# A change to a kernel

A Trainium2 kernel in Tile for eight cores. Each change is traced through the code before it is run; then its result is given, and at the end why.

## The reference

~~~python
import numpy as np
import jax
import jax.numpy as jnp
def _softmax(x, axis=-1):
    return jax.nn.softmax(x, axis=axis)
def _gelu(x):
    return jax.nn.gelu(x, approximate=True)
def _silu(x):
    return jax.nn.silu(x)
def _sigmoid(x):
    return jax.nn.sigmoid(x)
def _layernorm(x, axis=-1, eps=1e-05):
    m = jnp.mean(x, axis=axis, keepdims=True)
    v = jnp.var(x, axis=axis, keepdims=True)
    return (x - m) / jnp.sqrt(v + eps)
def _scatter_add(tgt, idx, src, axis=0):
    return tgt.at[idx].add(src)
def _segment_sum(src, seg, n):
    return jax.ops.segment_sum(src, seg, n)
kernel_name = 'mk_seq_preln_d1_jaxref_r4_77cb8c'
def setup_float32(seed: int=0):
    np.random.seed(seed)
    _w = jnp.asarray
    def _L0_attn_setup():
        import jax, jax.numpy as jnp
        import numpy as np
        BLOCK = 64
        EPS = 1e-06
        def _silu(x):
            return x * jax.nn.sigmoid(x)
        key = jax.random.key(0)
        k1, k2, k3, k4 = jax.random.split(key, 4)
        embed_dim, hidden_dim = (512, 512)
        b, n, h = (2, 1024, 16)
        x = jax.random.normal(k1, (b, n, embed_dim), dtype=jnp.float32)
        slope_rate = jax.random.uniform(k2, (h, 1, 1), dtype=jnp.float32, minval=0.01, maxval=1.0)
        W_qkvu = jax.random.normal(k3, (4 * hidden_dim, embed_dim), dtype=jnp.float32) / np.sqrt(embed_dim)
        W_out = jax.random.normal(k4, (embed_dim, hidden_dim), dtype=jnp.float32) / np.sqrt(hidden_dim)
        return {'x': x, 'slope_rate': slope_rate, 'W_qkvu': W_qkvu, 'W_out': W_out}
    _L0_attn_in = _L0_attn_setup()
    def _L0_ffn_setup():
        import jax, jax.numpy as jnp
        import numpy as np
        HIDDEN = 512
        INTER = 1408
        B, S = (2, 512)
        def _ternary(key, shape):
            return jax.random.randint(key, shape, -1, 2).astype(jnp.float32)
        key = jax.random.key(0)
        ks = jax.random.split(key, 7)
        x = jax.random.normal(ks[0], (B, S, HIDDEN), dtype=jnp.float32)
        gate_w = _ternary(ks[1], (INTER, HIDDEN))
        up_w = _ternary(ks[2], (INTER, HIDDEN))
        down_w = _ternary(ks[3], (HIDDEN, INTER))
        gate_s = jax.random.uniform(ks[4], (INTER,), minval=0.01, maxval=0.1, dtype=jnp.float32)
        up_s = jax.random.uniform(ks[5], (INTER,), minval=0.01, maxval=0.1, dtype=jnp.float32)
        down_s = jax.random.uniform(ks[6], (HIDDEN,), minval=0.01, maxval=0.1, dtype=jnp.float32)
        return {'x': x, 'gate_w': gate_w, 'up_w': up_w, 'down_w': down_w, 'gate_s': gate_s, 'up_s': up_s, 'down_s': down_s}
    _L0_ffn_in = _L0_ffn_setup()
    _d = {'L0_attn_x': _L0_attn_in['x'], 'L0_attn_slope_rate': _L0_attn_in['slope_rate'], 'L0_attn_W_qkvu': _L0_attn_in['W_qkvu'], 'L0_attn_W_out': _L0_attn_in['W_out'], 'L0_ffn_gate_w': _L0_ffn_in['gate_w'], 'L0_ffn_up_w': _L0_ffn_in['up_w'], 'L0_ffn_down_w': _L0_ffn_in['down_w'], 'L0_ffn_gate_s': _L0_ffn_in['gate_s'], 'L0_ffn_up_s': _L0_ffn_in['up_s'], 'L0_ffn_down_s': _L0_ffn_in['down_s']}
    _x0 = _d['L0_attn_x']
    _d['L0_attn_x'] = jax.random.normal(jax.random.fold_in(jax.random.key(0), 1), (4, 1024, 512), dtype=_x0.dtype)
    del _x0
    return _d
def reference_float32(L0_attn_x, L0_attn_slope_rate, L0_attn_W_qkvu, L0_attn_W_out, L0_ffn_gate_w, L0_ffn_up_w, L0_ffn_down_w, L0_ffn_gate_s, L0_ffn_up_s, L0_ffn_down_s):
    def _L0_attn_ref(x, slope_rate, W_qkvu, W_out):
        import jax, jax.numpy as jnp
        import numpy as np
        BLOCK = 64
        EPS = 1e-06
        def _silu(x):
            return x * jax.nn.sigmoid(x)
        b, n, embed_dim = x.shape
        h = slope_rate.shape[0]
        hidden_dim = W_qkvu.shape[0] // 4
        d = hidden_dim // h
        NB = n // BLOCK
        qkvu = x @ W_qkvu.T
        q, k, v, u = jnp.split(qkvu, 4, axis=-1)
        def to_heads(t):
            return t.reshape(b, n, h, d).transpose(0, 2, 1, 3)
        q = _silu(to_heads(q))
        k = _silu(to_heads(k))
        v = to_heads(v)
        s = slope_rate
        arr = jnp.arange(1, BLOCK + 1, dtype=x.dtype)
        q_decay = jnp.exp(-s * arr[:, None])
        k_decay = jnp.exp(-s * (BLOCK - arr[:, None]))
        idx = arr[:, None] - arr[None, :]
        diag_decay = jnp.exp(jnp.where(idx >= 0, -s * idx, -jnp.inf))
        block_decay = jnp.exp(-s * BLOCK)
        def blk(t):
            return t.reshape(b, h, NB, BLOCK, d).transpose(2, 0, 1, 3, 4)
        qb, kb, vb = (blk(q), blk(k), blk(v))
        def step(kv, inp):
            qi, ki, vi = inp
            qkv_none_diag = jnp.einsum('bhmd,bhde->bhme', qi * q_decay, kv)
            qk = jnp.einsum('bhmd,bhsd->bhms', qi, ki) * diag_decay
            qkv_diag = jnp.einsum('bhms,bhse->bhme', qk, vi)
            kv_new = block_decay * kv + jnp.einsum('bhsd,bhse->bhde', ki * k_decay, vi)
            return (kv_new, qkv_none_diag + qkv_diag)
        kv0 = jnp.zeros((b, h, d, d), dtype=jnp.float32)
        _, outs = jax.lax.scan(step, kv0, (qb, kb, vb))
        o = outs.transpose(1, 2, 0, 3, 4).reshape(b, h, n, d)
        o = o.transpose(0, 2, 1, 3).reshape(b, n, hidden_dim)
        o = o * jax.lax.rsqrt(jnp.mean(o * o, axis=-1, keepdims=True) + EPS)
        o = u * o
        return o @ W_out.T
    def _L0_ffn_ref(x, gate_w, up_w, down_w, gate_s, up_s, down_s):
        import jax, jax.numpy as jnp
        import numpy as np
        HIDDEN = 512
        INTER = 1408
        B, S = (2, 512)
        def _ternary(key, shape):
            return jax.random.randint(key, shape, -1, 2).astype(jnp.float32)
        b, s, h = x.shape
        xf = x.reshape(b * s, h)
        g = jnp.einsum('th,ih->ti', xf, gate_w) * gate_s
        u = jnp.einsum('th,ih->ti', xf, up_w) * up_s
        hdn = jax.nn.silu(g) * u
        out = jnp.einsum('ti,hi->th', hdn, down_w) * down_s
        return out.reshape(b, s, -1)
    x = L0_attn_x
    x = x + _L0_attn_ref(_layernorm(x, axis=-1), L0_attn_slope_rate, L0_attn_W_qkvu, L0_attn_W_out)
    x = x + _L0_ffn_ref(_layernorm(x, axis=-1), L0_ffn_gate_w, L0_ffn_up_w, L0_ffn_down_w, L0_ffn_gate_s, L0_ffn_up_s, L0_ffn_down_s)
    return x
_drawn_inputs = setup_float32
def setup_float32(seed=0):
    import zlib
    import numpy as np
    out = dict(_drawn_inputs(seed))
    spreads = {}
    factors = {}
    for name, (base, spread) in spreads.items():
        noise = np.random.default_rng([zlib.crc32(name.encode()), seed]).standard_normal(out[name].shape)
        drawn = base * np.exp(spread * noise) if base else spread * noise
        out[name] = jnp.asarray(drawn.astype(out[name].dtype))
    for name, factor in factors.items():
        out[name] = (out[name] * factor).astype(out[name].dtype)
    return out
def setup_inputs():
    return {k: jnp.asarray(v).astype(jnp.bfloat16) for k, v in setup_float32(0).items()}
def reference(**inputs):
    out = reference_float32(**{k: v.astype(jnp.float32) for k, v in inputs.items()})
    return jax.tree.map(lambda v: v.astype(jnp.bfloat16), out)
~~~

## The kernel

This version passes the check below.

~~~python
from contextlib import ExitStack
from concourse import bass, mybir
from concourse.libnrt import PhysicalAddress, logical_to_physical_core_id
from concourse.replica_groups import get_dma_mask_from_physical
BF = mybir.dt.bfloat16
F32 = mybir.dt.float32
ALU = mybir.AluOpType
ACT = mybir.ActivationFunctionType
POOL = mybir.EngineType.Pool
SP = mybir.EngineType.SP
ALL8 = ("core_a", "core_b", "hbm")
ARMS = 256
ENGINES = {mybir.EngineType.PE, mybir.EngineType.Activation, mybir.EngineType.DVE, POOL, SP}
def input_shard_spec():
    return {
        "L0_attn_x": (("core_a", "core_b"), "hbm", None),
        "L0_attn_W_out": (ALL8, None),
        "L0_ffn_gate_w": (None, ("core_b", "hbm")),
        "L0_ffn_up_w": (None, ("core_b", "hbm")),
        "L0_ffn_down_w": (ALL8, None),
        "L0_ffn_down_s": (ALL8,),
    }
def peer_of(arm, rank):
    logical = arm.logical - arm.logical % 8 + rank
    phys = logical_to_physical_core_id(logical, arm.node_id_4)
    return PhysicalAddress.from_phys(phys, arm.node_id_4)
def kernel(tc, ins, outs):
    nc = tc.nc
    out = outs[0]
    x_in = ins["L0_attn_x"]
    slope = ins["L0_attn_slope_rate"]
    wqkvu = ins["L0_attn_W_qkvu"]
    wout = ins["L0_attn_W_out"]
    gw, uw, dw = ins["L0_ffn_gate_w"], ins["L0_ffn_up_w"], ins["L0_ffn_down_w"]
    gs, us, ds_ = ins["L0_ffn_gate_s"], ins["L0_ffn_up_s"], ins["L0_ffn_down_s"]
    with ExitStack() as es:
        cp = es.enter_context(tc.sbuf_pool(name="const", bufs=1))
        wp = es.enter_context(tc.sbuf_pool(name="work", bufs=4))
        pp = es.enter_context(tc.psum_pool(name="pp", bufs=3))
        sp = es.enter_context(tc.psum_pool(name="sp", bufs=4))
        ap = es.enter_context(tc.psum_pool(name="ap", bufs=1))
        def ct(shape, dt, name, tag=None):
            return cp.tile(shape, dt, name=name, tag=tag or name)
        def ps(dt=F32, pool=pp):
            nm = {id(pp): "ps", id(sp): "sc", id(ap): "pa"}[id(pool)]
            return pool.tile([128, 512 if dt == F32 else 1024], dt, name=nm, tag=nm)
        ev1 = ct([128, 8, 512], BF, "ev1")
        ev2 = ct([128, 8, 1664], BF, "ev2")
        ev3 = ct([128, 8, 704], BF, "ev3")
        mine1 = ct([128, 512], BF, "mine1")
        mine2 = ct([128, 1664], BF, "mine2")
        mine3 = ct([128, 704], BF, "mine3")
        sin = ct([128, 128], BF, "sin")
        pieces = [(0, 0, 512), (1, 0, 512), (2, 0, 512), (3, 0, 256), (3, 256, 256)]
        gath = [ct([128, 8, n], BF, f"gath{i}") for i, (_, _, n) in enumerate(pieces)]
        nc.gpsimd.memset(sin[:], 0.0)
        cc = es.enter_context(
            tc.collective(
                replica_groups=[list(range(8))],
                shared_outs=[ev1[:], ev2[:], ev3[:], sin[:]] + [g[:] for g in gath],
                sems=4 + len(pieces),
            )
        )
        s_w1, s_w2, s_w3, s_st, *s_g = cc.sems
        es.enter_context(tc.manual_schedule(engines=ENGINES))
        groups = "R p f -> S p R f"
        nhalf = ct([128, 1], F32, "nhalf")
        nc.vector.memset(nhalf[:], -0.5)
        ones = ct([128, 1], BF, "ones")
        nc.vector.memset(ones[:], 1.0)
        warm = ct([128, 1], F32, "warm")
        nc.scalar.activation(warm[:], nhalf[:], ACT.Exp)
        slb = ct([128, 16], BF, "slb")
        nc.scalar.dma_start(
            slb[:], slope[:, :, :].rearrange("h a b -> (h a b)").partition_broadcast(128)
        )
        xs = ct([128, 4, 512], BF, "xs")
        xv = x_in[0].rearrange("(t p) f -> p t f", p=128)
        wk_n = ct([128, 4, 512], BF, "wk_n")
        wq_n = ct([128, 4, 512], BF, "wq_n")
        qview = wqkvu[0:512, :].rearrange("(m p) f -> p m f", p=128)
        kview = wqkvu[512:1024, :].rearrange("(m p) f -> p m f", p=128)
        for t0, t1 in ((0, 1), (1, 2), (2, 4)):
            nc.sync.dma_start(xs[:, t0:t1, :], xv[:, t0:t1, :])
        for h in range(2):
            nc.scalar.dma_start(wk_n[:, 2 * h : 2 * h + 2, :], kview[:, 2 * h : 2 * h + 2, :])
        vu = ct([128, 512], BF, "vu")
        gu_n = ct([128, 11, 128], BF, "gu_n")
        wo_n = ct([64, 512], BF, "wo_n")
        dw_n = ct([64, 1408], BF, "dw_n")
        gus = ct([22, 128], BF, "gus")
        dsc = ct([64, 1], BF, "dsc")
        for arm in tc.SwitchCoreId([SP], n=ARMS):
            r = arm.logical % 8
            nc.sync.dma_start(vu[:], wqkvu[1024 + r * 128 : 1152 + r * 128, :])
            nc.sync.dma_start(wq_n[:], qview)
            nc.sync.dma_start(gu_n[:], (gw if r < 4 else uw)[:, :].rearrange("(j p) f -> p j f", p=128))
        nc.sync.dma_start(wo_n[:], wout[:, :])
        nc.sync.dma_start(dsc[:], ds_[:].unsqueeze(1))
        nc.sync.dma_start(dw_n[:], dw[:, :])
        nc.sync.dma_start(gus[0:11, :], gs[:].rearrange("(j p) -> j p", p=128))
        nc.sync.dma_start(gus[11:22, :], us[:].rearrange("(j p) -> j p", p=128))
        ident = ct([128, 128], BF, "ident")
        nc.gpsimd.memset(ident[:], 0.0)
        nc.gpsimd.affine_select(
            out=ident[:], in_=ident[:], compare_op=ALU.not_equal, fill=1.0,
            base=0, pattern=[[-1, 128]], channel_multiplier=1,
        )
        idx = ct([128, 128], F32, "idx")
        nc.gpsimd.iota(idx[:], pattern=[[1, 128]], base=0, channel_multiplier=-1,
                       allow_small_or_imprecise_dtypes=True)
        nc.gpsimd.tensor_scalar_max(idx[:], idx[:], 0.0)
        mp1 = ct([128, 128], F32, "mp1")
        nc.gpsimd.iota(mp1[:], pattern=[[1, 128]], base=1, channel_multiplier=0,
                       allow_small_or_imprecise_dtypes=True)
        rem = ct([128, 1], F32, "rem")
        nc.gpsimd.iota(rem[:], pattern=[[1, 1]], base=127, channel_multiplier=-1,
                       allow_small_or_imprecise_dtypes=True)
        coff = ct([128, 4], F32, "coff")
        nc.gpsimd.iota(coff[:], pattern=[[128, 4]], base=0, channel_multiplier=0,
                       allow_small_or_imprecise_dtypes=True)
        arg = ct([128, 1552], F32, "arg")
        dec = ct([128, 16, 128], BF, "dec")
        qdec = ct([128, 4, 128], BF, "qdec")
        nsl = ct([128, 16], F32, "nsl")
        nsp = ct([128, 4], F32, "nsp")
        lamf = ct([128, 16], F32, "lamf")
        lam = lamf[:].rearrange("p (c g) -> p c g", c=4)
        kdec = ct([128, 16], F32, "kdec")
        mask = dec[:]
        nc.vector.tensor_scalar_mul(nsl[:], slb[:], -1.0)
        nslv = nsl[:].rearrange("p (g j) -> p j g", j=4)
        for h in range(8):
            nc.scalar.activation(mask[:, h, :], idx[:], ACT.Exp, scale=nsl[:, h : h + 1])
        def mask_arg(h0, h1):
            nc.gpsimd.tensor_tensor(
                arg[:, (h0 - 8) * 128 : (h1 - 8) * 128].rearrange("p (h m) -> p h m", m=128),
                idx[:].unsqueeze(1).to_broadcast([128, h1 - h0, 128]),
                nsl[:, h0:h1].unsqueeze(2).to_broadcast([128, h1 - h0, 128]), ALU.mult)
        def mask_exp(h0, h1):
            nc.scalar.activation(mask[:, h0:h1, :],
                                 arg[:, (h0 - 8) * 128 : (h1 - 8) * 128].rearrange("p (h m) -> p h m", m=128),
                                 ACT.Exp)
        def mask_tri(h0, h1):
            nc.gpsimd.affine_select(
                out=mask[:, h0:h1, :], in_=mask[:, h0:h1, :], compare_op=ALU.is_ge, fill=0.0,
                base=0, pattern=[[0, h1 - h0], [1, 128]], channel_multiplier=-1,
            )
        def decay_args():
            for j in range(4):
                nc.gpsimd.tensor_copy(nsp[32 * j : 32 * j + 32, :], nslv[32 * j : 32 * j + 32, j, :])
            nc.gpsimd.tensor_tensor(
                arg[:, 1024:1536].rearrange("p (g m) -> p g m", g=4),
                mp1[:].unsqueeze(1).to_broadcast([128, 4, 128]),
                nsp[:].unsqueeze(2).to_broadcast([128, 4, 128]), ALU.mult)
            nc.gpsimd.tensor_tensor(
                arg[:, 1536:1552].rearrange("p (c g) -> p c g", c=4),
                coff[:].unsqueeze(2).to_broadcast([128, 4, 4]),
                nsp[:].unsqueeze(1).to_broadcast([128, 4, 4]), ALU.mult)
        def decay_exps():
            nc.scalar.activation(qdec[:].rearrange("p g m -> p (g m)"), arg[:, 1024:1536], ACT.Exp)
            nc.scalar.activation(lamf[:], arg[:, 1536:1552], ACT.Exp)
            nc.scalar.activation(kdec[:], nsl[:], ACT.Exp, scale=rem[:])
        def evac(eng, dst, src):
            if eng == "v":
                nc.vector.tensor_copy(dst, src)
            else:
                nc.scalar.copy(dst, src)
        def transpose4(src, dst, eng, pool=None):
            p = ps(BF, pool or pp)
            for k in range(4):
                nc.tensor.transpose(
                    p[:, k * 128 : k * 128 + 128], src[:, k * 128 : k * 128 + 128], ident[:]
                )
            evac(eng, dst, p[:, 0:512].rearrange("p (k f) -> p k f", k=4))
        def ln_stats(src):
            st = wp.tile([128, 6], F32, name="st", tag="st")
            mv = wp.tile([128, 2], F32, name="mv", tag="mv")
            rs = wp.tile([128, 1], F32, name="rs", tag="rs")
            nc.vector.bn_stats(st[:], src)
            nc.vector.bn_aggr(mv[:], st[:])
            nc.gpsimd.tensor_scalar_add(rs[:], mv[:, 1:2], 1e-5)
            nc.gpsimd.tensor_tensor(rs[:], rs[:], nhalf[:], ALU.pow)
            return mv, rs
        def ln_apply(src, mv, rs):
            xn = wp.tile([128, 512], BF, name="xn", tag="xn")
            nc.vector.tensor_scalar(xn[:], src, mv[:, 0:1], rs[:], ALU.subtract, ALU.mult)
            return xn
        xT = ct([128, 4, 512], BF, "xT")
        wkT = ct([128, 4, 512], BF, "wkT")
        wqT = ct([128, 4, 512], BF, "wqT")
        msl = [slice(m * 128, m * 128 + 128) for m in range(4)]
        mask_arg(8, 12)
        s1 = [None] * 4
        s1[0] = ln_stats(xs[:, 0, :])
        s1[1] = ln_stats(xs[:, 1, :])
        xn0 = ln_apply(xs[:, 0, :], *s1[0])
        transpose4(wk_n[:, 0, :], wkT[:, :, msl[0]], "s", sp)
        transpose4(wk_n[:, 1, :], wkT[:, :, msl[1]], "s", sp)
        mask_exp(8, 12)
        transpose4(xn0, xT[:, :, msl[0]], "s")
        s1[2] = ln_stats(xs[:, 2, :])
        xn1 = ln_apply(xs[:, 1, :], *s1[1])
        transpose4(wk_n[:, 2, :], wkT[:, :, msl[2]], "s", sp)
        transpose4(wk_n[:, 3, :], wkT[:, :, msl[3]], "s", sp)
        s1[3] = ln_stats(xs[:, 3, :])
        transpose4(xn1, xT[:, :, msl[1]], "v")
        m1 = mine1[:].rearrange("p (k f) -> p k f", k=4)
        transpose4(vu, m1, "s")
        mask_arg(12, 16)
        decay_args()
        inc1 = cc.remote_dma_broadcast_einops(ev1[:], mine1[:], remote_sem=s_w1, repeat=groups)
        cc.wait_inc(s_w1, inc1, acquire=[ev1[:]])
        xn2 = ln_apply(xs[:, 2, :], *s1[2])
        transpose4(xn2, xT[:, :, msl[2]], "v")
        xn3 = ln_apply(xs[:, 3, :], *s1[3])
        for m in range(2):
            transpose4(wq_n[:, m, :], wqT[:, :, msl[m]], "v", sp)
        transpose4(xn3, xT[:, :, msl[3]], "v")
        mask_exp(12, 16)
        decay_exps()
        warm2 = ct([128, 1], F32, "warm2")
        nc.scalar.activation(warm2[:], nhalf[:], ACT.Silu)
        for m in range(2, 4):
            transpose4(wq_n[:, m, :], wqT[:, :, msl[m]], "v", sp)
        for h in range(0, 16, 4):
            mask_tri(h, h + 4)
        kT = ct([128, 4, 512], BF, "kT")
        qT = ct([128, 4, 512], BF, "qT")
        qd = ct([128, 4, 512], BF, "qd")
        uT = ct([128, 4, 512], BF, "uT", "wq_n")
        vN = ct([128, 4, 512], BF, "vN")
        kd = ct([128, 4, 512], BF, "kd")
        def proj(w, dst, g):
            p = ps()
            for k in range(4):
                nc.tensor.matmul(p[:], lhsT=w[:, k, msl[g]], rhs=xT[:, k, :],
                                 start=k == 0, stop=k == 3)
            nc.scalar.activation(dst[:, g, :], p[:], ACT.Silu)
        def qdecay(g):
            nc.gpsimd.tensor_tensor(
                qd[:, g, :].rearrange("p (c m) -> p c m", c=4),
                qT[:, g, :].rearrange("p (c m) -> p c m", c=4),
                qdec[:, g, :].unsqueeze(1).to_broadcast([128, 4, 128]), ALU.mult)
        gusT = ct([128, 22], F32, "gusT")
        dsf = ct([64, 1], F32, "dsf")
        dd = ct([64, 64], BF, "dd")
        def share2():
            p = ps()
            for k in range(4):
                nc.tensor.matmul(p[:, k * 64 : k * 64 + 64], lhsT=wo_n[:, msl[k]],
                                 rhs=ident[0:64, 0:64], start=True, stop=True)
            nc.scalar.copy(mine2[:, 1408:1664], p[:, 0:256])
            for j0, j1 in ((0, 6), (6, 11)):
                p = ps(BF)
                for j in range(j0, j1):
                    nc.tensor.transpose(p[:, (j - j0) * 128 : (j - j0) * 128 + 128],
                                        gu_n[:, j, :], ident[:])
                nc.scalar.copy(mine2[:, j0 * 128 : j1 * 128], p[:, 0 : (j1 - j0) * 128])
            inc2 = cc.remote_dma_broadcast_einops(ev2[:], mine2[:], remote_sem=s_w2, repeat=groups)
            cc.wait_inc(s_w2, inc2, acquire=[ev2[:]])
        def share3():
            p = ps(BF)
            nc.tensor.transpose(p[:, 0:22], gus[:], ident[0:22, 0:22])
            nc.scalar.copy(gusT[:], p[:, 0:22])
            for j0, j1 in ((0, 8), (8, 11)):
                p = ps()
                for j in range(j0, j1):
                    nc.tensor.matmul(p[:, (j - j0) * 64 : (j - j0) * 64 + 64],
                                     lhsT=dw_n[:, j * 128 : j * 128 + 128],
                                     rhs=dd[:], start=True, stop=True)
                nc.scalar.copy(mine3[:, j0 * 64 : j1 * 64], p[:, 0 : (j1 - j0) * 64])
        def send3():
            inc3 = cc.remote_dma_broadcast_einops(ev3[:], mine3[:], remote_sem=s_w3, repeat=groups)
            cc.wait_inc(s_w3, inc3, acquire=[ev3[:]])
        P = [None] * 16
        def scores(g):
            banks = [ps(pool=sp) for _ in range(4)]
            for c in range(4):
                for j in range(4):
                    sl_ = slice(32 * j, 32 * j + 32)
                    nc.tensor.matmul(banks[j][:, msl[c]], lhsT=kT[sl_, g, msl[c]],
                                     rhs=qT[sl_, g, msl[c]], start=True, stop=True)
            for j in range(4):
                pt = cp.tile([128, 4, 128], BF, name="P", tag=f"P{4 * g + j}")
                src = banks[j][:].rearrange("p (c m) -> p c m", c=4)
                if j % 2:
                    raw = wp.tile([128, 4, 128], BF, name="raw", tag="raw", bufs=2)
                    nc.scalar.copy(raw[:], src)
                    src = raw[:]
                nc.vector.tensor_tensor(
                    pt[:], src, mask[:, 4 * g + j, :].unsqueeze(1).to_broadcast([128, 4, 128]),
                    ALU.mult)
                P[4 * g + j] = pt
        def vproj(t):
            p = ps()
            for k in range(4):
                nc.tensor.matmul(p[:], lhsT=xT[:, k, msl[t]], rhs=ev1[:, 0:4, msl[k]],
                                 start=k == 0, stop=k == 3)
            nc.scalar.copy(vN[:, t, :], p[:])
        def kdecay(t):
            p = ps(BF)
            for g in range(4):
                nc.tensor.transpose(p[:, msl[g]], kT[:, g, msl[t]], ident[:])
            nc.vector.tensor_tensor(
                kd[:, t, :].rearrange("p (h d) -> p h d", h=16),
                p[:, 0:512].rearrange("p (h d) -> p h d", h=16),
                kdec[:].unsqueeze(2).to_broadcast([128, 16, 32]), ALU.mult)
        proj(wkT, kT, 0)
        proj(wqT, qT, 0)
        proj(wkT, kT, 1)
        scores(0)
        qdecay(0)
        proj(wqT, qT, 1)
        share2()
        proj(wkT, kT, 2)
        scores(1)
        qdecay(1)
        nc.gpsimd.tensor_copy(dsf[:], dsc[:])
        nc.gpsimd.tensor_scalar_mul(dd[:], ident[0:64, 0:64], dsf[:, 0:1])
        proj(wqT, qT, 2)
        proj(wkT, kT, 3)
        vproj(0)
        scores(2)
        qdecay(2)
        kdecay(0)
        vproj(1)
        kdecay(1)
        vproj(2)
        kdecay(2)
        vproj(3)
        kdecay(3)
        pa = ps(pool=ap)
        L = ct([128, 4, 128], F32, "L")
        fs = ct([128, 128], BF, "fs")
        tmp = ct([128, 128], F32, "tmp")
        nc.gpsimd.memset(L[:, 0, :], 0.0)
        def b3(a):
            return a.rearrange("p (g e) -> p g e", g=4)
        def states(c):
            for g in range(4):
                for j in range(4):
                    h = 4 * g + j
                    nc.tensor.matmul(
                        pa[32 * j : 32 * j + 32, c * 128 + g * 32 : c * 128 + g * 32 + 32],
                        lhsT=kd[:, c, h * 32 : h * 32 + 32], rhs=vN[:, c, h * 32 : h * 32 + 32],
                        start=True, stop=True)
        proj(wqT, qT, 3)
        qdecay(3)
        for c in range(4):
            states(c)
        nc.vector.tensor_copy(L[:, 1, :], pa[:, msl[0]])
        lam1 = lam[:, 1, :].unsqueeze(2).to_broadcast([128, 4, 32])
        for c in range(1, 4):
            nc.vector.tensor_tensor(b3(tmp[:]), b3(L[:, c, :]), lam1, ALU.mult)
            dst = L[:, c + 1, :] if c < 3 else fs[:]
            nc.vector.tensor_tensor(dst, tmp[:], pa[:, msl[c]], ALU.add)
        for arm in tc.SwitchCoreId([POOL], n=ARMS):
            r = arm.logical % 8
            if r % 2 == 0:
                to = peer_of(arm, r + 1)
                cc.remote_dma(sin[:], fs[:], remote_sem=s_st, pid=to.pnc, routing_id=to.rid,
                              dma_engine_mask=get_dma_mask_from_physical(arm.pa.phys, to.phys))
            else:
                cc.wait_inc(s_st, 16, acquire=[sin[:]])
        scores(3)
        def uproj(half, g):
            hs = slice(half * 256, half * 256 + 256)
            p = ps()
            for k in range(4):
                nc.tensor.matmul(p[:, 0:256], lhsT=ev1[:, 4 + g, msl[k]], rhs=xT[:, k, hs],
                                 start=k == 0, stop=k == 3)
            nc.scalar.mul(uT[:, g, hs], p[:, 0:256], 512.0 ** 0.5)
        for g in range(4):
            uproj(0, g)
        share3()
        send3()
        S = ct([128, 4, 128], F32, "S")
        Sb = ct([128, 4, 128], BF, "Sb")
        nc.vector.tensor_tensor(
            S[:].rearrange("p c (g e) -> p c g e", g=4),
            b3(sin[:]).unsqueeze(1).to_broadcast([128, 4, 4, 32]),
            lam.unsqueeze(3).to_broadcast([128, 4, 4, 32]), ALU.mult)
        nc.vector.tensor_tensor(Sb[:], S[:], L[:], ALU.add)
        uo = ct([128, 4, 512], BF, "uo", "wkT")
        osq = ct([128, 4, 512], BF, "osq", "kd")
        x1 = ct([128, 4, 512], F32, "x1")
        x2T = ct([128, 4, 512], BF, "x2T", "wqT")
        po = [ps(pool=sp) for _ in range(4)]
        def av(c):
            for g in range(4):
                for j in range(4):
                    h = 4 * g + j
                    nc.tensor.matmul(po[c][32 * j : 32 * j + 32, msl[g]],
                                     lhsT=vN[:, c, h * 32 : h * 32 + 32], rhs=P[h][:, c, :],
                                     start=g == 0, stop=False)
        def inter(c):
            for g in range(4):
                for j in range(4):
                    sl_ = slice(32 * j, 32 * j + 32)
                    nc.tensor.matmul(po[c][sl_, msl[g]],
                                     lhsT=Sb[sl_, c, g * 32 : g * 32 + 32], rhs=qd[sl_, g, msl[c]],
                                     start=False, stop=g == 3,
                                     tile_position=(32 * j, 32 * j))
            pv = po[c][:].rearrange("p (g m) -> p g m", g=4)
            nc.scalar.activation(osq[:, :, msl[c]], pv, ACT.Square)
        def gated(c):
            pv = po[c][:].rearrange("p (g m) -> p g m", g=4)
            nc.vector.tensor_tensor(uo[:, :, msl[c]], pv, uT[:, :, msl[c]], ALU.mult)
        rmss = [None] * 4
        def rms(t):
            pr = ps(pool=ap)
            for g in range(4):
                nc.tensor.matmul(pr[:, 0:1], lhsT=osq[:, g, msl[t]], rhs=ones[:],
                                 start=g == 0, stop=g == 3)
            r = wp.tile([128, 1], F32, name="rms", tag="rms")
            nc.vector.tensor_scalar_add(r[:], pr[:, 0:1], 512e-6)
            nc.gpsimd.tensor_tensor(r[:], r[:], nhalf[:], ALU.pow)
            rmss[t] = r
        lnd = [None] * 4
        def outproj(t):
            p = ps()
            for g in range(4):
                nc.tensor.matmul(p[:], lhsT=uo[:, g, msl[t]],
                                 rhs=ev2[:, :, 1408 + g * 64 : 1408 + g * 64 + 64],
                                 start=g == 0, stop=g == 3)
            return p
        def resid(t, p):
            nc.vector.scalar_tensor_tensor(x1[:, t, :], p[:], rmss[t][:], xs[:, t, :],
                                           ALU.mult, ALU.add)
        def stats2(t):
            lnd[t] = ln_stats(x1[:, t, :])
        def ln2(t):
            lnd[t] = ln_apply(x1[:, t, :], *lnd[t])
        def trans2(t):
            transpose4(lnd[t], x2T[:, :, msl[t]], "s")
        av(0)
        av(1)
        inter(0)
        inter(1)
        gated(0)
        gated(1)
        rms(0)
        rms(1)
        p0 = outproj(0)
        p1 = outproj(1)
        resid(0, p0)
        stats2(0)
        for g in range(4):
            uproj(1, g)
        av(2)
        av(3)
        resid(1, p1)
        ln2(0)
        stats2(1)
        inter(2)
        inter(3)
        gated(2)
        ln2(1)
        trans2(0)
        trans2(1)
        gated(3)
        hd = ct([128, 11, 512], BF, "hd")
        def gate_up(t0, n, j):
            hs = slice(t0 * 128, t0 * 128 + n)
            p = ps(pool=sp)
            for w in range(2):
                for k in range(4):
                    nc.tensor.matmul(p[:, w * n : w * n + n],
                                     lhsT=ev2[:, 4 * w + k, j * 128 : j * 128 + 128],
                                     rhs=x2T[:, k, hs], start=k == 0, stop=k == 3)
            sg = wp.tile([128, n], BF, name="sg", tag=f"sg{n}")
            nc.scalar.activation(sg[:], p[:, 0:n], ACT.Silu, scale=gusT[:, j : j + 1])
            nc.vector.scalar_tensor_tensor(hd[:, j, hs], p[:, n : 2 * n], gusT[:, 11 + j : 12 + j],
                                           sg[:], ALU.mult, ALU.mult)
        ov = out[:, :, :].rearrange("b (h t p) f -> p t (b h) f", h=2, t=4)
        def down(i):
            t, c0, n = pieces[i]
            p = ps()
            for j in range(11):
                nc.tensor.matmul(p[:, 0:n], lhsT=hd[:, j, msl[t]],
                                 rhs=ev3[:, c0 // 64 : (c0 + n) // 64, j * 64 : j * 64 + 64],
                                 start=j == 0, stop=j == 10)
            y = wp.tile([128, n], BF, name="y", tag=f"y{i}", bufs=1)
            nc.vector.tensor_tensor(y[:], p[:, 0:n], x1[:, t, c0 : c0 + n], ALU.add)
            for arm in tc.SwitchCoreId([POOL, SP], n=ARMS):
                r = arm.logical % 8
                to = peer_of(arm, 0)
                if r != 0:
                    cc.remote_dma(gath[i][:, r, :], y[:], remote_sem=s_g[i], pid=to.pnc,
                                  routing_id=to.rid,
                                  dma_engine_mask=get_dma_mask_from_physical(arm.pa.phys, to.phys))
                else:
                    n_in = 0
                    for q in range(1, 8):
                        n_in += bin(get_dma_mask_from_physical(
                            peer_of(arm, q).phys, arm.pa.phys)).count("1")
                    cc.wait_inc(s_g[i], n_in, acquire=[gath[i][:]])
                    nc.sync.dma_start(ov[:, t, 0, c0 : c0 + n], y[:])
                    nc.sync.dma_start(ov[:, t, 1:8, c0 : c0 + n], gath[i][:, 1:8, :])
        pend = {}
        for j in range(11):
            gate_up(0, 256, j)
            if j == 0:
                rms(2)
                pend[2] = outproj(2)
            elif j == 1:
                resid(2, pend[2])
                stats2(2)
                rms(3)
                pend[3] = outproj(3)
            elif j == 2:
                resid(3, pend[3])
                ln2(2)
                stats2(3)
            elif j == 4:
                ln2(3)
                trans2(2)
            elif j == 6:
                trans2(3)
        down(0)
        down(1)
        for j in range(11):
            gate_up(2, 128, j)
        down(2)
        for j in range(11):
            gate_up(3, 128, j)
        down(3)
        down(4)
~~~

## The check

Each version is built for the chip and then run in the instruction-level simulator with its race detector on. The run must end, and the outputs must be finite and agree with the reference within bounds. A version can fail by a data race, a semaphore race, a deadlock, NaN or inf, wrong values, a read of memory that it has not written, or a refusal by the build. The simulator fills memory that was never written with NaN and refuses most reads of bytes that still belong to an earlier tile. Tile gives a tile its slot at its first write; tiles of one tag take their slots in the order in which the code first writes them, while other ready work may be reordered; a deadlock over slots is found when the kernel is built.

## Change 1, to the kernel above

~~~diff
--- before.py
+++ after.py
@@ -70,33 +70,62 @@
         nc.vector.memset(ones[:], 1.0)
         warm = ct([128, 1], F32, "warm")
         nc.scalar.activation(warm[:], nhalf[:], ACT.Exp)
-        slb = ct([128, 16], BF, "slb")
-        nc.scalar.dma_start(
-            slb[:], slope[:, :, :].rearrange("h a b -> (h a b)").partition_broadcast(128)
-        )
         xs = ct([128, 4, 512], BF, "xs")
         xv = x_in[0].rearrange("(t p) f -> p t f", p=128)
         wk_n = ct([128, 4, 512], BF, "wk_n")
         wq_n = ct([128, 4, 512], BF, "wq_n")
         qview = wqkvu[0:512, :].rearrange("(m p) f -> p m f", p=128)
         kview = wqkvu[512:1024, :].rearrange("(m p) f -> p m f", p=128)
-        for t0, t1 in ((0, 1), (1, 2), (2, 4)):
-            nc.sync.dma_start(xs[:, t0:t1, :], xv[:, t0:t1, :])
-        for h in range(2):
-            nc.scalar.dma_start(wk_n[:, 2 * h : 2 * h + 2, :], kview[:, 2 * h : 2 * h + 2, :])
+        slh = ct([16, 1], BF, "slh")
+        slb = ct([128, 16], BF, "slb")
+        fd = ct([16, 256], BF, "fd")
+        mask = ct([128, 16, 128], BF, "mask")
+        qdec = ct([128, 4, 128], BF, "qdec")
+        nc.sync.dma_start(slh[:], slope[:, :, 0])
+        nc.sync.dma_start(xs[:, 0, :], xv[:, 0, :])
+        nc.sync.dma_start(
+            slb[:], slope[:, :, :].rearrange("h a b -> (h a b)").partition_broadcast(128)
+        )
+        nc.sync.dma_start(xs[:, 1, :], xv[:, 1, :])
+        nc.sync.dma_start(wk_n[:, 0:2, :], kview[:, 0:2, :])
+        nc.sync.dma_start(xs[:, 2:4, :], xv[:, 2:4, :])
+        nc.sync.dma_start(wk_n[:, 2:4, :], kview[:, 2:4, :])
+        dist = ct([16, 128], F32, "dist")
+        nc.gpsimd.iota(dist[:], pattern=[[-1, 128]], base=127, channel_multiplier=0,
+                       allow_small_or_imprecise_dtypes=True)
+        nc.gpsimd.memset(fd[:, 128:256], 0.0)
+        nslh = ct([16, 1], F32, "nslh")
+        nc.vector.tensor_scalar_mul(nslh[:], slh[:], -1.0)
+        nc.scalar.activation(fd[:, 0:128], dist[:], ACT.Exp, scale=nslh[:])
+        fdd = tc.dram_tile([16, 256], BF, name="fdd")
         vu = ct([128, 512], BF, "vu")
         gu_n = ct([128, 11, 128], BF, "gu_n")
         wo_n = ct([64, 512], BF, "wo_n")
         dw_n = ct([64, 1408], BF, "dw_n")
         gus = ct([22, 128], BF, "gus")
         dsc = ct([64, 1], BF, "dsc")
+        def load_mask(g):
+            src = fdd[:]
+            nc.sync.dma_start(
+                mask[:, 4 * g : 4 * g + 4, :],
+                bass.AP(src.tensor, src.offset + 4 * g * 256, [[1, 128], [256, 4], [1, 128]]))
         for arm in tc.SwitchCoreId([SP], n=ARMS):
             r = arm.logical % 8
             nc.sync.dma_start(vu[:], wqkvu[1024 + r * 128 : 1152 + r * 128, :])
             nc.sync.dma_start(wq_n[:], qview)
             nc.sync.dma_start(gu_n[:], (gw if r < 4 else uw)[:, :].rearrange("(j p) f -> p j f", p=128))
+        nc.sync.dma_start(fdd[:], fd[:])
+        load_mask(0)
         nc.sync.dma_start(wo_n[:], wout[:, :])
+        load_mask(1)
         nc.sync.dma_start(dsc[:], ds_[:].unsqueeze(1))
+        for j in range(4):
+            src = fdd[:]
+            nc.sync.dma_start(
+                qdec[32 * j : 32 * j + 32, :, :],
+                bass.AP(src.tensor, src.offset + j * 256 + 128, [[0, 32], [1024, 4], [1, 128]]))
+        load_mask(2)
+        load_mask(3)
         nc.sync.dma_start(dw_n[:], dw[:, :])
         nc.sync.dma_start(gus[0:11, :], gs[:].rearrange("(j p) -> j p", p=128))
         nc.sync.dma_start(gus[11:22, :], us[:].rearrange("(j p) -> j p", p=128))
@@ -106,61 +135,29 @@
             out=ident[:], in_=ident[:], compare_op=ALU.not_equal, fill=1.0,
             base=0, pattern=[[-1, 128]], channel_multiplier=1,
         )
-        idx = ct([128, 128], F32, "idx")
-        nc.gpsimd.iota(idx[:], pattern=[[1, 128]], base=0, channel_multiplier=-1,
-                       allow_small_or_imprecise_dtypes=True)
-        nc.gpsimd.tensor_scalar_max(idx[:], idx[:], 0.0)
-        mp1 = ct([128, 128], F32, "mp1")
-        nc.gpsimd.iota(mp1[:], pattern=[[1, 128]], base=1, channel_multiplier=0,
-                       allow_small_or_imprecise_dtypes=True)
         rem = ct([128, 1], F32, "rem")
         nc.gpsimd.iota(rem[:], pattern=[[1, 1]], base=127, channel_multiplier=-1,
                        allow_small_or_imprecise_dtypes=True)
         coff = ct([128, 4], F32, "coff")
         nc.gpsimd.iota(coff[:], pattern=[[128, 4]], base=0, channel_multiplier=0,
                        allow_small_or_imprecise_dtypes=True)
-        arg = ct([128, 1552], F32, "arg")
-        dec = ct([128, 16, 128], BF, "dec")
-        qdec = ct([128, 4, 128], BF, "qdec")
         nsl = ct([128, 16], F32, "nsl")
-        nsp = ct([128, 4], F32, "nsp")
+        larg = ct([128, 16], F32, "larg")
         lamf = ct([128, 16], F32, "lamf")
         lam = lamf[:].rearrange("p (c g) -> p c g", c=4)
-        kdec = ct([128, 16], F32, "kdec")
-        mask = dec[:]
-        nc.vector.tensor_scalar_mul(nsl[:], slb[:], -1.0)
+        kdec = ct([128, 16], BF, "kdec")
+        nc.gpsimd.tensor_scalar_mul(nsl[:], slb[:], -1.0)
         nslv = nsl[:].rearrange("p (g j) -> p j g", j=4)
-        for h in range(8):
-            nc.scalar.activation(mask[:, h, :], idx[:], ACT.Exp, scale=nsl[:, h : h + 1])
-        def mask_arg(h0, h1):
+        for j in range(4):
+            sl_ = slice(32 * j, 32 * j + 32)
             nc.gpsimd.tensor_tensor(
-                arg[:, (h0 - 8) * 128 : (h1 - 8) * 128].rearrange("p (h m) -> p h m", m=128),
-                idx[:].unsqueeze(1).to_broadcast([128, h1 - h0, 128]),
-                nsl[:, h0:h1].unsqueeze(2).to_broadcast([128, h1 - h0, 128]), ALU.mult)
-        def mask_exp(h0, h1):
-            nc.scalar.activation(mask[:, h0:h1, :],
-                                 arg[:, (h0 - 8) * 128 : (h1 - 8) * 128].rearrange("p (h m) -> p h m", m=128),
-                                 ACT.Exp)
-        def mask_tri(h0, h1):
-            nc.gpsimd.affine_select(
-                out=mask[:, h0:h1, :], in_=mask[:, h0:h1, :], compare_op=ALU.is_ge, fill=0.0,
-                base=0, pattern=[[0, h1 - h0], [1, 128]], channel_multiplier=-1,
-            )
-        def decay_args():
-            for j in range(4):
-                nc.gpsimd.tensor_copy(nsp[32 * j : 32 * j + 32, :], nslv[32 * j : 32 * j + 32, j, :])
-            nc.gpsimd.tensor_tensor(
-                arg[:, 1024:1536].rearrange("p (g m) -> p g m", g=4),
-                mp1[:].unsqueeze(1).to_broadcast([128, 4, 128]),
-                nsp[:].unsqueeze(2).to_broadcast([128, 4, 128]), ALU.mult)
-            nc.gpsimd.tensor_tensor(
-                arg[:, 1536:1552].rearrange("p (c g) -> p c g", c=4),
-                coff[:].unsqueeze(2).to_broadcast([128, 4, 4]),
-                nsp[:].unsqueeze(1).to_broadcast([128, 4, 4]), ALU.mult)
-        def decay_exps():
-            nc.scalar.activation(qdec[:].rearrange("p g m -> p (g m)"), arg[:, 1024:1536], ACT.Exp)
-            nc.scalar.activation(lamf[:], arg[:, 1536:1552], ACT.Exp)
-            nc.scalar.activation(kdec[:], nsl[:], ACT.Exp, scale=rem[:])
+                larg[sl_, :].rearrange("p (c g) -> p c g", c=4),
+                coff[sl_, :].unsqueeze(2).to_broadcast([32, 4, 4]),
+                nslv[sl_, j, :].unsqueeze(1).to_broadcast([32, 4, 4]), ALU.mult)
+        nc.scalar.activation(kdec[:], nsl[:], ACT.Exp, scale=rem[:])
+        nc.scalar.activation(lamf[:], larg[:], ACT.Exp)
+        warm2 = ct([128, 1], F32, "warm2")
+        nc.scalar.activation(warm2[:], nhalf[:], ACT.Silu)
         def evac(eng, dst, src):
             if eng == "v":
                 nc.vector.tensor_copy(dst, src)
@@ -190,41 +187,31 @@
         wkT = ct([128, 4, 512], BF, "wkT")
         wqT = ct([128, 4, 512], BF, "wqT")
         msl = [slice(m * 128, m * 128 + 128) for m in range(4)]
-        mask_arg(8, 12)
         s1 = [None] * 4
         s1[0] = ln_stats(xs[:, 0, :])
         s1[1] = ln_stats(xs[:, 1, :])
         xn0 = ln_apply(xs[:, 0, :], *s1[0])
+        s1[2] = ln_stats(xs[:, 2, :])
+        xn1 = ln_apply(xs[:, 1, :], *s1[1])
         transpose4(wk_n[:, 0, :], wkT[:, :, msl[0]], "s", sp)
         transpose4(wk_n[:, 1, :], wkT[:, :, msl[1]], "s", sp)
-        mask_exp(8, 12)
-        transpose4(xn0, xT[:, :, msl[0]], "s")
-        s1[2] = ln_stats(xs[:, 2, :])
-        xn1 = ln_apply(xs[:, 1, :], *s1[1])
+        transpose4(xn0, xT[:, :, msl[0]], "v")
         transpose4(wk_n[:, 2, :], wkT[:, :, msl[2]], "s", sp)
-        transpose4(wk_n[:, 3, :], wkT[:, :, msl[3]], "s", sp)
         s1[3] = ln_stats(xs[:, 3, :])
         transpose4(xn1, xT[:, :, msl[1]], "v")
         m1 = mine1[:].rearrange("p (k f) -> p k f", k=4)
         transpose4(vu, m1, "s")
-        mask_arg(12, 16)
-        decay_args()
         inc1 = cc.remote_dma_broadcast_einops(ev1[:], mine1[:], remote_sem=s_w1, repeat=groups)
         cc.wait_inc(s_w1, inc1, acquire=[ev1[:]])
         xn2 = ln_apply(xs[:, 2, :], *s1[2])
+        transpose4(wk_n[:, 3, :], wkT[:, :, msl[3]], "s", sp)
         transpose4(xn2, xT[:, :, msl[2]], "v")
         xn3 = ln_apply(xs[:, 3, :], *s1[3])
-        for m in range(2):
-            transpose4(wq_n[:, m, :], wqT[:, :, msl[m]], "v", sp)
+        transpose4(wq_n[:, 0, :], wqT[:, :, msl[0]], "s", sp)
+        transpose4(wq_n[:, 1, :], wqT[:, :, msl[1]], "s", sp)
         transpose4(xn3, xT[:, :, msl[3]], "v")
-        mask_exp(12, 16)
-        decay_exps()
-        warm2 = ct([128, 1], F32, "warm2")
-        nc.scalar.activation(warm2[:], nhalf[:], ACT.Silu)
         for m in range(2, 4):
             transpose4(wq_n[:, m, :], wqT[:, :, msl[m]], "v", sp)
-        for h in range(0, 16, 4):
-            mask_tri(h, h + 4)
         kT = ct([128, 4, 512], BF, "kT")
         qT = ct([128, 4, 512], BF, "qT")
         qd = ct([128, 4, 512], BF, "qd")
@@ -289,7 +276,7 @@
                     nc.scalar.copy(raw[:], src)
                     src = raw[:]
                 nc.vector.tensor_tensor(
-                    pt[:], src, mask[:, 4 * g + j, :].unsqueeze(1).to_broadcast([128, 4, 128]),
+                    pt[:], src, mask[:, 4 * g + j, ::-1].unsqueeze(1).to_broadcast([128, 4, 128]),
                     ALU.mult)
                 P[4 * g + j] = pt
         def vproj(t):
@@ -326,10 +313,6 @@
         kdecay(0)
         vproj(1)
         kdecay(1)
-        vproj(2)
-        kdecay(2)
-        vproj(3)
-        kdecay(3)
         pa = ps(pool=ap)
         L = ct([128, 4, 128], F32, "L")
         fs = ct([128, 128], BF, "fs")
@@ -345,16 +328,28 @@
                         pa[32 * j : 32 * j + 32, c * 128 + g * 32 : c * 128 + g * 32 + 32],
                         lhsT=kd[:, c, h * 32 : h * 32 + 32], rhs=vN[:, c, h * 32 : h * 32 + 32],
                         start=True, stop=True)
-        proj(wqT, qT, 3)
-        qdecay(3)
-        for c in range(4):
-            states(c)
-        nc.vector.tensor_copy(L[:, 1, :], pa[:, msl[0]])
         lam1 = lam[:, 1, :].unsqueeze(2).to_broadcast([128, 4, 32])
-        for c in range(1, 4):
+        def chain(c):
+            if c == 0:
+                nc.vector.tensor_copy(L[:, 1, :], pa[:, msl[0]])
+                return
             nc.vector.tensor_tensor(b3(tmp[:]), b3(L[:, c, :]), lam1, ALU.mult)
             dst = L[:, c + 1, :] if c < 3 else fs[:]
             nc.vector.tensor_tensor(dst, tmp[:], pa[:, msl[c]], ALU.add)
+        states(0)
+        chain(0)
+        vproj(2)
+        kdecay(2)
+        states(1)
+        chain(1)
+        vproj(3)
+        kdecay(3)
+        states(2)
+        chain(2)
+        proj(wqT, qT, 3)
+        states(3)
+        chain(3)
+        qdecay(3)
         for arm in tc.SwitchCoreId([POOL], n=ARMS):
             r = arm.logical % 8
             if r % 2 == 0:
@@ -440,23 +435,23 @@
         inter(1)
         gated(0)
         gated(1)
+        for g in range(4):
+            uproj(1, g)
         rms(0)
         rms(1)
         p0 = outproj(0)
         p1 = outproj(1)
         resid(0, p0)
         stats2(0)
-        for g in range(4):
-            uproj(1, g)
-        av(2)
-        av(3)
         resid(1, p1)
         ln2(0)
         stats2(1)
+        av(2)
+        av(3)
         inter(2)
         inter(3)
+        ln2(1)
         gated(2)
-        ln2(1)
         trans2(0)
         trans2(1)
         gated(3)
@@ -515,11 +510,10 @@
                 stats2(3)
             elif j == 4:
                 ln2(3)
-                trans2(2)
-            elif j == 6:
-                trans2(3)
         down(0)
+        trans2(2)
         down(1)
+        trans2(3)
         for j in range(11):
             gate_up(2, 128, j)
         down(2)
~~~

### Trace

1. The diff, hunk by hunk.
   - Loads: `slh`, `fd` [16,256], `mask` and `qdec` become tiles filled through a DRAM tile `fdd`. `dist` and `nslh` are new, and `xs` and `wk_n` now load on SP. `load_mask(g)` and four `qdec` loads are hand-built DRAM patterns.
   - Decay setup: `idx`, `mp1`, `arg`, `dec`, `nsp`, `mask_arg`, `mask_exp`, `mask_tri`, `decay_args` and `decay_exps` go. `larg` is new, `kdec` becomes BF, and `warm2` moves up.
   - Front: transposes of `wk_n`, `wq_n` and `xn` are reordered and some change evacuation engine.
   - `scores`: the mask is read with `::-1`.
   - States: `states(c)` and `chain(c)` are interleaved with `vproj`, `kdecay` and `proj(wqT, qT, 3)` over bank `pa`.
   - Back: `uproj(1, g)`, `av(2)`, `av(3)`, `ln2(1)`, `trans2(2)` and `trans2(3)` move.

2. Contents of `fd`. `dist` is `base=127` with step -1, so `dist[h,i] = 127-i`: 127 at i=0, 63 at i=64, 0 at i=127. `nslh = -s`. `nc.scalar.activation(fd[:, 0:128], dist[:], ACT.Exp, scale=nslh[:])` gives `fd[h,i] = exp(-s(127-i))`. `nc.gpsimd.memset(fd[:, 128:256], 0.0)` gives zeros in columns 128 to 255. All 256 columns are therefore written, on the same 16 partitions that the store to `fdd` covers.

3. Does the mask survive its new form? `load_mask(g)` starts at `4 * g * 256` with `[[1,128],[256,4],[1,128]]`, so `mask[p,4g+j,x] = fd[4g+j, p+x]`. The largest column is 127+127=254, inside the row of 256; the last head is 15, at offset 3840, ending at 4094 of 4096. `scores` reads x=127-m, hence column p+127-m.
   - p=0, m=0: column 127, value 1.
   - p=5, m=64: column 68, value exp(-59s), which is m-p=59.
   - p=100, m=20: column 207, value 0, the causal cut.
   - p=127, m=127: column 127, value 1.

   This equals the removed exponent plus triangle. The reversed read has unit step backwards in SBUF, with a legal element alignment. The mask is right.

4. Does `qdec` keep its values? The removed code had `mp1` with `base=1`, multiplied by `nsp`, so `qdec[32j+d,g,m] = exp(-s_h(m+1))` with h=4g+j. The new load is `bass.AP(src.tensor, src.offset + j * 256 + 128, [[0, 32], [1024, 4], [1, 128]])`. The element address is j*256 + 128 + g*1024 + m, which is row 4g+j, column 128+m.
   - j=0, g=0, m=0: row 0, column 128.
   - j=1, g=2, m=64: row 9, column 192.
   - j=3, g=3, m=127: row 15, column 255.

   All of these lie in columns 128 to 255.

5. Who writes those columns with a decay? The only writers of `fd` are the activation on `0:128` and the memset on `128:256`. `fdd` has one writer, `nc.sync.dma_start(fdd[:], fd[:])`. So every `qdec` element is 0.0 rather than exp(-s(m+1)); at m=0 and s=0.1 the right value is about 0.905.

6. Consequence. `qdecay(g)` is unchanged and multiplies `qT` by `qdec`, so `qd` is all zero for every g. `inter(c)` has `rhs=qd[sl_, g, msl[c]]`, so it adds zero to `po[c]`. The carried state `Sb`, the received `sin` and the whole chain lose their effect. What remains is attention within each 128-token chunk. The reference carries `kv` through the scan.

7. Could this be too small to see? Slopes lie between 0.01 and 1 over 16 heads. At the first token of a later chunk only one key remains, where a head with s=0.1 should see about ten. The query and key pass through Silu, so their products have a positive bias. The following RMS scaling by `rmss` rescales the token's whole row, and W_out, the second layer norm and the feed-forward carry the change on. At a mean over slopes near one half, the lost share is sizeable for the first tens of tokens in seven of eight chunks per sequence. That is far past bf16 rounding.

8. Does anything else stop the run earlier? The `fdd` write and its reads all sit on SP. The Trainium skill's page on DMA says one queue does not order a read after a write, so the semaphore that Tile derives from access to the `fdd` tile must do so. The hand-built pattern names `src.tensor`, the same tensor. `fd` in turn needs `slh`, loaded first on SP, so SP waits for ACT and GpSimd without a cycle.

9. `larg` slices start at partitions 0, 32, 64 and 96 and cover all 16 columns before `lamf` reads them. The column order c*4+g matches `lam`. `kdec` is exp(-s(127-p)) in BF, a dtype that `kdecay` takes on DVE.

10. `pa`: `states(0)` writes columns 0 to 127 and `chain(0)` copies them, then `states(1)` writes 128 to 255. Each matmul is a closed group, so clearing bits leaves earlier data, as the Trainium skill's PSUM page states. The bank is shared by TensorE and DVE, and Tile serialises same-bank access. `chain(c)` reads `L[:, c, :]` written by `chain(c-1)`, and `fs` comes from `chain(3)` before the send.

11. Slots. `uproj(1, g)` needs `pp` slots before `p0` and `p1` take two; the third serves transposes. `av(2)` and `av(3)` take the remaining two `sc` slots. `trans2(2)` and `trans2(3)` come before `gate_up(2, 128, j)` and `gate_up(3, 128, j)`, and `gate_up(0, 256, j)` reads only tokens 0 to 255. No circular wait appears.

12. Weighing. The zero `qdec` is certain on every schedule and yields finite values: zeros times finite states, with the intra-chunk diagonal keeping the RMS away from zero. The ordering of `fdd` is only a lesser doubt. The forecast is a run that ends with outputs missing the inter-chunk attention term.

Verdict before the run: it gives wrong values (chance of passing: 4 in 100).

### Result

The version gave wrong values.

~~~text
AssertionError: relative error 2.876130e-01 > 2e-2
assert 0.2876129758784701 < 0.02
~~~

## Trying a fix

Step 5 found it: columns 128 to 255 of `fd` are zero, so `qdec` is zero and the relative error is 2.876130e-01 against 2e-2. The mask needs those zeros, so this repair leaves them and supplies exp(-s(m+1)) in columns of its own.

~~~diff
--- before.py
+++ after.py
@@ -79,5 +79,5 @@
         slh = ct([16, 1], BF, "slh")
         slb = ct([128, 16], BF, "slb")
-        fd = ct([16, 256], BF, "fd")
+        fd = ct([16, 384], BF, "fd")
         mask = ct([128, 16, 128], BF, "mask")
         qdec = ct([128, 4, 128], BF, "qdec")
@@ -95,8 +95,12 @@
                        allow_small_or_imprecise_dtypes=True)
         nc.gpsimd.memset(fd[:, 128:256], 0.0)
+        qdist = ct([16, 128], F32, "qdist")
+        nc.gpsimd.iota(qdist[:], pattern=[[1, 128]], base=1, channel_multiplier=0,
+                       allow_small_or_imprecise_dtypes=True)
         nslh = ct([16, 1], F32, "nslh")
         nc.vector.tensor_scalar_mul(nslh[:], slh[:], -1.0)
         nc.scalar.activation(fd[:, 0:128], dist[:], ACT.Exp, scale=nslh[:])
-        fdd = tc.dram_tile([16, 256], BF, name="fdd")
+        nc.scalar.activation(fd[:, 256:384], qdist[:], ACT.Exp, scale=nslh[:])
+        fdd = tc.dram_tile([16, 384], BF, name="fdd")
         vu = ct([128, 512], BF, "vu")
         gu_n = ct([128, 11, 128], BF, "gu_n")
@@ -109,5 +113,5 @@
             nc.sync.dma_start(
                 mask[:, 4 * g : 4 * g + 4, :],
-                bass.AP(src.tensor, src.offset + 4 * g * 256, [[1, 128], [256, 4], [1, 128]]))
+                bass.AP(src.tensor, src.offset + 4 * g * 384, [[1, 128], [384, 4], [1, 128]]))
         for arm in tc.SwitchCoreId([SP], n=ARMS):
             r = arm.logical % 8
@@ -124,5 +128,5 @@
             nc.sync.dma_start(
                 qdec[32 * j : 32 * j + 32, :, :],
-                bass.AP(src.tensor, src.offset + j * 256 + 128, [[0, 32], [1024, 4], [1, 128]]))
+                bass.AP(src.tensor, src.offset + j * 384 + 256, [[0, 32], [1536, 4], [1, 128]]))
         load_mask(2)
         load_mask(3)
~~~

The `qdec` load now reads row 4g+j, columns 256 to 383, which hold exp(-s(m+1)); its last element is 6143 of 6144. The mask still ends at column 254 and keeps its zeros. The new tile and wider rows take less SBUF than the removed `arg`. The remaining risk is a second numerical fault behind the large error, such as in the state chain, but steps 9 and 10 hold. Chance of passing: 90 in 100.

The patched version passed the check.

The run confirms the cause: with exp(-s(m+1)) in columns 256 to 383 the outputs agree within bounds, though the patched version was not run on a chip. The patch cures the fault. It gives up none of the change, but adds one iota, one activation and 128 columns to the store. A separate DRAM tile for the second ramp would also do. The run does not test the wider mask stride alone.

## Why change 1 failed

The deciding rule is arithmetic in the code: a window of a stored table holds only what the writers of its columns put there, and the load adds no decay of its own. Before the change `mp1` with `base=1`, multiplied by `nsp`, gave `qdec` its own exponents, apart from the mask. A chip would compute the same zeros and be wrong too.

The trace in hindsight. The verdict was right. Steps 4 and 5 decided it and hold. Step 1 is wrong in two details that do not touch the verdict: only `mask` and `qdec` are filled through `fdd`, while `slh` is loaded from `slope` and `fd` is computed on chip and is the source of `fdd`; and `xs` was already loaded on SP, so of `xs` and `wk_n` only `wk_n` moved there. Recounted: j=1, g=2, m=64 in step 4 is 256 + 128 + 2048 + 64 = 2496 = 9*256 + 192. The last mask element in step 3, 3840 + 254 = 4094, also holds. Step 7 argued that the loss would be far past rounding, and the run bears that out. The lesser doubt that step 12 left over the ordering of `fdd` is settled for the simulator, and so is the reading of the slots in step 11: the patched version keeps the same order of loads and slots and passed.

To carry over. When computed tables are replaced by windows into one stored ramp, work out the first, a middle and the last address of every window and name the writer of those columns, checking the distance they hold against the removed formula.
